# A change to a kernel

A Trainium2 kernel in Tile for eight cores. Each change is traced through the code before it is run; then its result is given, and at the end why.

## The inputs

From the reference program:

~~~python
kernel_name = 'mk_adj_resnorm_d1_adj_r2_4fe635'
_drawn_inputs = setup_float32
def setup_float32(seed: int=0):
    np.random.seed(seed)
    _w = jnp.asarray
    def _rec_inputs():
        import jax
        import jax.numpy as jnp
        _gk = jax.random.key(0)
        x = 7.22e-05 + 1 * jax.random.normal(jax.random.fold_in(_gk, 1), (32, 256, 256), jnp.float32)
        _a = jax.random.bernoulli(jax.random.fold_in(_gk, 2), 0.0625, (32, 256, 256))
        _a = jnp.logical_or(_a, jnp.swapaxes(_a, -1, -2))
        _a = jnp.logical_or(_a, jnp.eye(256, dtype=bool))
        _af = _a.astype(jnp.float32)
        _af = _af * jax.random.uniform(jax.random.fold_in(_gk, 3), (32, 256, 256), jnp.float32, 0.05, 1)
        adj = _af
        return (x, adj)
    x, adj = _rec_inputs()
    def _L0_gnn_setup():
        import jax, jax.numpy as jnp
        import numpy as np
        EMBED_DIM = 256
        NUM_HEADS = 8
        HEAD_DIM = EMBED_DIM // NUM_HEADS
        SCALE = HEAD_DIM ** (-0.5)
        B, S = (16, 512)
        key = jax.random.key(0)
        ks = jax.random.split(key, 12)
        init = lambda k, shape: jax.random.normal(k, shape, dtype=jnp.float32) * EMBED_DIM ** (-0.5)
        return {'x': jax.random.normal(ks[0], (B, S, EMBED_DIM), dtype=jnp.float32), 'adj_matrix': jax.random.uniform(ks[1], (B, S, S), dtype=jnp.float32), 'bond_matrix': jax.random.uniform(ks[2], (B, S, S), dtype=jnp.float32), 'Wq': init(ks[3], (EMBED_DIM, EMBED_DIM)), 'bq': jnp.zeros((EMBED_DIM,), jnp.float32), 'Wk': init(ks[4], (EMBED_DIM, EMBED_DIM)), 'bk': jnp.zeros((EMBED_DIM,), jnp.float32), 'Wv': init(ks[5], (EMBED_DIM, EMBED_DIM)), 'bv': jnp.zeros((EMBED_DIM,), jnp.float32), 'Wo': init(ks[6], (EMBED_DIM, EMBED_DIM)), 'bo': jnp.zeros((EMBED_DIM,), jnp.float32), 'seq_len': S}
    _L0_gnn_all = _L0_gnn_setup()
    _L0_gnn_in = {k: v for k, v in _L0_gnn_all.items() if k in ('Wq', 'bq', 'Wk', 'bk', 'Wv', 'bv', 'Wo', 'bo')}
    del _L0_gnn_all
    return {'x': x, 'adj': adj, 'L0_gnn_Wq': _L0_gnn_in['Wq'], 'L0_gnn_bq': _L0_gnn_in['bq'], 'L0_gnn_Wk': _L0_gnn_in['Wk'], 'L0_gnn_bk': _L0_gnn_in['bk'], 'L0_gnn_Wv': _L0_gnn_in['Wv'], 'L0_gnn_bv': _L0_gnn_in['bv'], 'L0_gnn_Wo': _L0_gnn_in['Wo'], 'L0_gnn_bo': _L0_gnn_in['bo']}
def setup_float32(seed=0):
    import zlib
    import numpy as np
    out = dict(_drawn_inputs(seed))
    spreads = {'L0_gnn_bq': (0.0, 0.457),
     'L0_gnn_bk': (0.0, 0.57),
     'L0_gnn_bv': (0.0, 0.1),
     'L0_gnn_bo': (0.0, 0.1)}
    factors = {}
    for name, (base, spread) in spreads.items():
        noise = np.random.default_rng([zlib.crc32(name.encode()), seed]).standard_normal(out[name].shape)
        drawn = base * np.exp(spread * noise) if base else spread * noise
        out[name] = jnp.asarray(drawn.astype(out[name].dtype))
    for name, factor in factors.items():
        out[name] = (out[name] * factor).astype(out[name].dtype)
    return out
def setup_inputs():
    return {k: jnp.asarray(v).astype(jnp.bfloat16) for k, v in setup_float32(0).items()}
~~~

## The kernel

This version passes the check below.

~~~python
from concourse import bass, mybir
from concourse.kernels.custom_comms.mesh import tile_mesh_allgather_device
from concourse.masks import make_identity
from concourse.replica_groups import (
    CoreAddress,
    get_dma_mask_from_physical,
    logical_to_physical_core_id,
)
BF16 = mybir.dt.bfloat16
F32 = mybir.dt.float32
AF = mybir.ActivationFunctionType
ALU = mybir.AluOpType
AX = mybir.AxisListType
POOL = mybir.EngineType.Pool
SP = mybir.EngineType.SP
B, S, E, H, D = 4, 256, 256, 8, 32
EPS = 1e-5
SCALE2 = 2.0 * D ** -0.5
CHIP = [list(range(8))]
SUM_FLOOR, SUM_CEIL = 1e-30, 1e30
CORES = ("core_a", "core_b", "hbm")
def input_shard_spec():
    return {"x": (CORES, None, None), "adj": (CORES, None, None)}
def route_to_rank0(arm):
    rank = arm.logical % 8
    me = logical_to_physical_core_id(arm.logical, 0)
    dst = logical_to_physical_core_id(arm.logical - rank, 0)
    to = CoreAddress.from_physical(dst)
    return rank, to.pnc, to.rid, get_dma_mask_from_physical(me, dst)
def arrivals_at_rank0(arm):
    dst = logical_to_physical_core_id(arm.logical, 0)
    return sum(
        get_dma_mask_from_physical(logical_to_physical_core_id(arm.logical + r, 0), dst).bit_count()
        for r in range(1, 8)
    )
def kernel(tc, ins, outs):
    nc = tc.nc
    x, adj, out = ins["x"], ins["adj"], outs[0]
    L = B - 1
    HALVED = (2, 3)
    with (
        tc.sbuf_pool(name="const", bufs=1) as const,
        tc.sbuf_pool(name="work", bufs=2) as work,
        tc.psum_pool(name="ps_s", bufs=2) as ps_s,
        tc.psum_pool(name="ps_m", bufs=3) as ps_m,
        tc.psum_pool(name="ps_c", bufs=1) as ps_c,
    ):
        xa = const.tile([128, B, 2, 2, E], BF16, name="xa")
        wn = {k: const.tile([128, 2, E], BF16, name=f"wn_{k}") for k in "qkvo"}
        wTall = const.tile([128, 4, 2, E], BF16, name="wTall")
        wT = {k: wTall[:, i] for i, k in enumerate("qkvo")}
        bias = const.tile([128, 4, 2], BF16, name="bias")
        bvp = const.tile([128, 2], BF16, name="bvp")
        bo2 = const.tile([128, E], BF16, name="bo2")
        ones = const.tile([128, 128], BF16, name="ones")
        half = const.tile([128, 2], F32, name="half")
        eps = const.tile([128, 1], F32, name="eps")
        ident = const.tile([128, 128], BF16, name="ident")
        wop = const.tile([128, 2, E], BF16, name="wop")
        perm = const.tile([128, 2, 4, 2, D], BF16, name="perm")
        cent = const.tile([128, 2, E], BF16, name="cent")
        warm = const.tile([128, 256], BF16, name="warm")
        xaT2 = const.tile([128, 2, 2, 2, S], BF16, name="xaT23")
        qk2 = [[const.tile([128, 2, S], BF16, name=f"qk23_{i}{g}") for g in range(2)] for i in range(2)]
        xaT = [const.tile([128, 2, 2, S], BF16, name=f"xaT{b}") for b in range(2)] + [xaT2[:, i] for i in range(2)]
        qT, kT = (
            [[const.tile([128, S], BF16, name=f"qk{i}{b}{g}") for g in range(2)] for b in range(2)]
            + [[qk2[i][g][:, n] for g in range(2)] for n in range(2)]
            for i in range(2)
        )
        va = [const.tile([128, 2, H, D + 1], BF16, name=f"va{b}") for b in range(B)]
        rall = const.tile([128, B, 2, H], F32, name="rall")
        y = [const.tile([128, 2, E], BF16, name=f"y{b}") for b in range(2)]
        yh = {(b, j): const.tile([128, E], BF16, name=f"yh{b}{j}") for b in HALVED for j in range(2)}
        land = [const.tile([128, 7, 2, E], BF16, name=f"land{b}") for b in range(2)]
        landh = {(b, j): const.tile([128, 7, E], BF16, name=f"landh{b}{j}") for b in HALVED for j in range(2)}
        landings = [t[:] for t in land] + [t[:] for t in landh.values()]
        safe = const.tile([128, 2], F32, name="safe")
        all_safe = const.tile([128, 8, 2], F32, name="all_safe")
        total = const.tile([128, 1], F32, name="total")
        verdict = const.tile([128, 1], mybir.dt.int32, name="verdict")
        ones32 = const.tile([128, 128], F32, name="ones32")
        ys = const.tile([128, B, 2, E], BF16, name="ys")
        every = const.tile([128, 8, B * 2 * E], BF16, name="every")
        def load(i, src, b):
            nc.sync.dma_start(out=xa[:, b, i], in_=src[b].rearrange("(j p) e -> p j e", p=128))
        def load_w(k):
            nc.sync.dma_start(
                out=wn[k][:], in_=ins[f"L0_gnn_W{k}"][:, :].rearrange("(g p) e -> p g e", p=128)
            )
        def load_bias(i):
            src = ins[f"L0_gnn_b{'qkvo'[i]}"]
            nc.gpsimd.dma_start(out=bias[:, i], in_=src[:].rearrange("(g p) -> p g", p=128))
        nc.scalar.preload_act_table_set("natural_log_exp_and_others")
        nc.vector.memset(warm[:], 0.0)
        load(0, x, 0)
        load_w("q")
        load_w("k")
        load(1, adj, 0)
        load_w("v")
        load(0, x, 1)
        load(1, adj, 1)
        load_w("o")
        for b in HALVED:
            load(0, x, b)
            load(1, adj, b)
        make_identity(nc, ident[:])
        for i in range(4):
            load_bias(i)
        nc.vector.memset(ones[:], 1.0)
        nc.vector.memset(bo2[:], 0.0)
        nc.gpsimd.memset(half[:], -0.5)
        nc.gpsimd.memset(eps[:], EPS)
        for b in range(B):
            nc.gpsimd.memset(va[b][:, :, :, D : D + 1], 1.0)
        nc.gpsimd.memset(cent[:], -1.0 / E)
        for g in range(2):
            nc.gpsimd.tensor_scalar(
                cent[:, g, g * 128 : (g + 1) * 128], ident[:], -1.0 / E, None, op0=ALU.add
            )
        for g in range(2):
            nc.gpsimd.tensor_copy(
                wop[:, g].rearrange("p (r G d) -> p r G d", G=2, d=D),
                wn["o"][:, g].rearrange("p (G r d) -> p r G d", G=2, d=D),
            )
        nc.gpsimd.memset(ones32[:], 1.0)
        nc.gpsimd.memset(safe[:], 0.0)
        nc.gpsimd.memset(perm[:], 0.0)
        for g in range(2):
            nc.gpsimd.tensor_copy(perm[:, g, :, g], ident[:].rearrange("p (r d) -> p r d", d=D))
        def act_copy(o, i):
            nc.scalar.activation(o, i, AF.Copy)
        def dve_copy(o, i):
            nc.vector.tensor_copy(o, i)
        def transposes(p, src):
            for ec in range(2):
                for j in range(2):
                    nc.tensor.transpose(
                        p[:, ec, j * 128 : (j + 1) * 128], src[:, j, ec * 128 : (ec + 1) * 128], ident[:]
                    )
        def transpose4(dst, src, copy):
            p = ps_m.tile([128, 2, 256], BF16, name="pt4", tag="m")
            transposes(p, src)
            copy(dst, p[:])
        def transpose_xa(b, copy):
            p = ps_m.tile([128, 2, 2, 256], BF16, name="pt8", tag="m")
            for i in range(2):
                transposes(p[:, i], xa[:, b, i])
            copy(xaT[b][:, :], p[:])
        def transpose_w(ks, g, copy):
            p = ps_m.tile([128, len(ks), 2, 128], BF16, name="ptw", tag="m")
            for n, k in enumerate(ks):
                for ec in range(2):
                    nc.tensor.transpose(p[:, n, ec], wn[k][:, g, ec * 128 : (ec + 1) * 128], ident[:])
            i = "qkvo".index(ks[0])
            copy(wTall[:, i : i + len(ks), :, g * 128 : (g + 1) * 128], p[:])
        def proj_mm(which, b, g, p):
            for ec in range(2):
                nc.tensor.matmul(
                    p, wT[which][:, ec, g * 128 : (g + 1) * 128], xaT[b][:, 0, ec], start=ec == 0, stop=ec == 1
                )
        def proj_evac(which, b, g, p, eng):
            i = "qk".index(which)
            dst = (qT, kT)[i][b][g][:, :]
            bp = bias[:, i, g : g + 1]
            if eng == "act":
                nc.scalar.activation(dst, p, AF.Identity, bias=bp)
            else:
                nc.vector.tensor_scalar(dst, p, bp, None, op0=ALU.add)
        def proj_qk_mm(which, b):
            p = ps_m.tile([128, 2, S], F32, name="pq", tag="m")
            for g in range(2):
                proj_mm(which, b, g, p[:, g])
            return p
        def proj_qk_evac(which, b, p, eng):
            for g in range(2):
                proj_evac(which, b, g, p[:, g], eng)
        def proj_qk(which, b, eng):
            proj_qk_evac(which, b, proj_qk_mm(which, b), eng)
        def proj_qk_group(b, g, engs, split):
            if split:
                p = [
                    ps_m.tile([128, S], F32, name="pq0", tag="m")[:],
                    ps_c.tile([128, S], F32, name="pk0", tag="c")[:],
                ]
            else:
                pq = ps_m.tile([128, 2, S], F32, name="pqk", tag="m")
                p = [pq[:, 0], pq[:, 1]]
            for i, k in enumerate("qk"):
                proj_mm(k, b, g, p[i])
            for i, k in enumerate("qk"):
                proj_evac(k, b, g, p[i], engs[i])
        def proj_pair(which):
            i = "qk".index(which)
            for g in range(2):
                p = ps_m.tile([128, 2, S], F32, name="pq2", tag="m")
                for ec in range(2):
                    nc.tensor.matmul(
                        p[:], wT[which][:, ec, g * 128 : (g + 1) * 128], xaT2[:, :, 0, ec],
                        start=ec == 0, stop=ec == 1,
                    )
                nc.scalar.activation(qk2[i][g][:], p[:], AF.Identity, bias=bias[:, i, g : g + 1])
        def proj_v(b, copy):
            p = ps_m.tile([128, 2, H, D], F32, name="pv", tag="m")
            for kc in range(2):
                for ec in range(2):
                    nc.tensor.matmul(
                        p[:, kc], xaT[b][:, 0, ec, kc * 128 : (kc + 1) * 128], wT["v"][:, ec],
                        start=ec == 0, stop=ec == 1,
                    )
            copy(va[b][:, :, :, 0:D], p[:])
        def prep_out(copy):
            p = ps_m.tile([128, 2, E], F32, name="pw", tag="m")
            for a in range(2):
                for g in range(2):
                    nc.tensor.matmul(
                        p[:, a], wop[:, g, a * 128 : (a + 1) * 128], cent[:, g], start=g == 0, stop=g == 1
                    )
            copy(wT["o"], p[:])
        def prep_bias_rows():
            p = ps_m.tile([128, 2], F32, name="pbv", tag="m")
            for a in range(2):
                for g in range(2):
                    nc.tensor.matmul(
                        p[:, a : a + 1], perm[:, g, 2 * a : 2 * a + 2].rearrange("p r G d -> p (r G d)"),
                        bias[:, 2, g : g + 1], start=g == 0, stop=g == 1,
                    )
            act_copy(bvp[:], p[:])
        def prep_bias():
            p = ps_m.tile([1, E], F32, name="pb", tag="m")
            for a in range(2):
                nc.tensor.matmul(p[:], bvp[:, a : a + 1], wT["o"][:, a], start=a == 0, stop=False)
            for g in range(2):
                nc.tensor.matmul(p[:], bias[:, 3, g : g + 1], cent[:, g], start=False, stop=g == 1)
            act_copy(bo2[0:1, :], p[:])
        def unit_mm(b, u):
            if b not in HALVED:
                s = ps_s.tile([128, 2, 2, S], F32, name="s", tag="s")
                for kc in range(2):
                    for hh in range(2):
                        g, r = divmod(2 * u + hh, 4)
                        rw = slice(32 * r, 32 * r + 32)
                        nc.tensor.matmul(
                            s[:, hh, kc], kT[b][g][rw, kc * 128 : (kc + 1) * 128], qT[b][g][rw, :],
                            start=True, stop=True,
                        )
                return s
            j, a = divmod(u, 2)
            s = ps_s.tile([128, 2, 2, 2, 128], F32, name="s2", tag="s")
            for g in range(2):
                for kc in range(2):
                    for rr in range(2):
                        r = 2 * a + rr
                        rw = slice(32 * r, 32 * r + 32)
                        nc.tensor.matmul(
                            s[:, rr, g, kc], kT[b][g][rw, kc * 128 : (kc + 1) * 128],
                            qT[b][g][rw, j * 128 : (j + 1) * 128], start=True, stop=True,
                        )
            return s
        def parts(b, u):
            n = 2 if (b, u) == (L, 3) else 4
            return [slice(i, i + n) for i in range(0, 4, n)]
        def unit_mult(b, u, s):
            if b not in HALVED:
                m = work.tile([128, 2, 2, S], BF16, name="m", tag="sm", bufs=4)
                nc.vector.tensor_tensor(
                    m[:], s[:], xaT[b][:, 1].unsqueeze(1).to_broadcast([128, 2, 2, S]), op=ALU.mult
                )
                return m
            j, a = divmod(u, 2)
            m = work.tile([128, 4, 2, 128], BF16, name="m2", tag="sm", bufs=4)
            for i in parts(b, u):
                n = i.stop - i.start
                nc.vector.tensor_tensor(
                    m[:, i], s[:].rearrange("p r g k q -> p (r g) k q")[:, i],
                    xaT[b][:, 1, :, j * 128 : (j + 1) * 128].unsqueeze(1).to_broadcast([128, n, 2, 128]),
                    op=ALU.mult,
                )
            return m
        def unit_exp(b, u, m, pT):
            if b not in HALVED:
                nc.scalar.activation(pT[:, 2 * u : 2 * u + 2], m[:], AF.Exp, scale=SCALE2)
                return
            j, a = divmod(u, 2)
            for i in parts(b, u):
                nc.scalar.activation(
                    pT[:, j, 4 * a + i.start : 4 * a + i.stop], m[:, i], AF.Exp, scale=SCALE2
                )
        def pv_tile(alt=False, n=H):
            if alt:
                return ps_m.tile([128, n, D + 1], F32, name="cm", tag="m")
            return ps_c.tile([128, n, D + 1], F32, name="c", tag="c")
        def flat(c):
            return c[:].rearrange("p h d -> p (h d)")[:, 0 : 32 * c.shape[1]]
        def pv_mm(b, j, pT, c, rows, base=0):
            for r in rows:
                for g in range(2):
                    h = 4 * g + r
                    for kc in range(2):
                        if b in HALVED:
                            lhs = pT[:, j, 2 * r + g, kc]
                        else:
                            lhs = pT[:, h, kc, j * 128 : (j + 1) * 128]
                        nc.tensor.matmul(
                            c[:, 2 * r + g - base], lhs, va[b][:, kc, h], start=kc == 0, stop=kc == 1
                        )
        def pv_norm(b, js, cs, outs, base=0):
            n = cs[0].shape[1]
            rs = [rall[:, b, j, base : base + n].unsqueeze(2) for j in js]
            for r, c in zip(rs, cs):
                nc.vector.reciprocal(r, c[:, :, D : D + 1])
            for r, c, o in zip(rs, cs, outs):
                nc.vector.tensor_tensor(
                    o.rearrange("p (h d) -> p h d", d=D), c[:, :, 0:D], r.to_broadcast([128, n, D]), op=ALU.mult
                )
        def ctx_T(cns, blocks, copy):
            n = 128 * len(cns)
            pt = ps_m.tile([128, len(blocks), n], BF16, name="pt", tag="m")
            for i, cn in enumerate(cns):
                for k, a in enumerate(blocks):
                    nc.tensor.transpose(
                        pt[:, k, i * 128 : (i + 1) * 128], cn[:, a * 128 : (a + 1) * 128], ident[:]
                    )
            cT = work.tile([128, len(blocks), n], BF16, name="cT", tag="cT", bufs=3)
            copy(cT[:], pt[:])
            return cT
        def dummies(dst, n):
            for _ in range(n):
                nc.tensor.matmul(dst, warm[:, 0:128], warm[:, 0 : dst.shape[1]], start=True, stop=True)
        def out_res(b, js, late=False, dummy=0):
            if late:
                o = ps_s.tile([128, 4, E], F32, name="ol", tag="s")[:, 0 : len(js)]
            else:
                o = ps_m.tile([128, len(js), E], F32, name="o", tag="m")
            dummies(o[:, 0], dummy)
            for i, j in enumerate(js):
                for ec in range(2):
                    nc.tensor.matmul(
                        o[:, i], xaT[b][:, 0, ec, j * 128 : (j + 1) * 128], cent[:, ec],
                        start=i + ec == 0, stop=False,
                    )
                nc.tensor.matmul(o[:, i], ones[:], bo2[:], start=False, stop=False)
            return o
        def out_ctx(o, cT, blocks=(0, 1), last=True):
            n = o.shape[1]
            for i in range(n):
                for k, a in enumerate(blocks):
                    nc.tensor.matmul(
                        o[:, i], cT[:, k, i * 128 : (i + 1) * 128], wT["o"][:, a],
                        start=False, stop=last and k == len(blocks) - 1 and i == n - 1,
                    )
        def rstd_pool(ss):
            n = ss.shape[1]
            nc.gpsimd.tensor_scalar(ss[:], ss[:], 1.0 / E, EPS, op0=ALU.mult, op1=ALU.add)
            nc.gpsimd.tensor_tensor(ss[:], ss[:], half[:, 0:n], op=ALU.pow)
        def stats_act(o):
            n = o.shape[1]
            sq = work.tile([128, E], F32, name="sqa", tag="sqa")
            ss = work.tile([128, n], F32, name="ssa", tag="ssa", bufs=4)
            for j in range(n):
                nc.scalar.activation(sq[:], o[:, j], AF.Square, accum_out=ss[:, j : j + 1])
            return ss
        def scale_pool(b, oc, ss):
            nc.gpsimd.tensor_tensor(
                y[b][:], oc[:], ss[:].unsqueeze(2).to_broadcast([128, 2, E]), op=ALU.mult
            )
        def evac_out(o):
            oc = work.tile([128, 2, E], F32, name="oc", tag="oc")
            act_copy(oc[:], o[:])
            return oc
        def norm_pool(b, o):
            oc = evac_out(o)
            sq = work.tile([128, 2, E], F32, name="sq", tag="sq")
            ss = work.tile([128, 2], F32, name="ss", tag="ss")
            nc.gpsimd.tensor_tensor(sq[:], oc[:], oc[:], op=ALU.mult)
            w = E // 2
            while w:
                dst = sq[:, :, 0:w] if w > 1 else ss[:].unsqueeze(2)
                nc.gpsimd.tensor_tensor(dst, sq[:, :, 0:w], sq[:, :, w : 2 * w], op=ALU.add)
                w //= 2
            rstd_pool(ss)
            scale_pool(b, oc, ss)
        def norm_mixed(b, o):
            ss = stats_act(o)
            rstd_pool(ss)
            scale_pool(b, evac_out(o), ss)
        def rstd_act(ss, scale):
            nc.scalar.activation(ss, ss, AF.Ln, scale=scale, bias=eps[:])
            nc.scalar.activation(ss, ss, AF.Exp, scale=-0.5)
        def stats_dve(o):
            st = work.tile([128, 6], F32, name="st", tag="st")
            mv = work.tile([128, 2], F32, name="mv", tag="mv")
            nc.vector.bn_stats(st[:], o)
            nc.vector.bn_aggr(mv[:], st[:])
            return mv
        def count_safe():
            r = rall[:].rearrange("p b j h -> p (b j h)")
            lim = work.tile([128, B * 2 * H], F32, name="lim")
            ok = work.tile([128, B * 2 * H], F32, name="ok")
            nc.vector.tensor_scalar(lim[:], r, 1.0 / SUM_CEIL, 1.0 / SUM_FLOOR, op0=ALU.max, op1=ALU.min)
            nc.vector.tensor_tensor(ok[:], lim[:], r, op=ALU.is_equal)
            nc.vector.reduce_sum(safe[:, 0:1], ok[:], axis=AX.X)
        def load_verdict():
            p = ps_c.tile([128, 16], F32, name="pf", tag="c")
            nc.tensor.matmul(p[:], ones32[:], all_safe[:].rearrange("p r f -> p (r f)"), start=True, stop=True)
            nc.vector.reduce_sum(total[:], p[:], axis=AX.X)
            nc.vector.tensor_copy(verdict[:], total[:])
            return nc.values_load(verdict[0:1, 0:1], min_val=0, max_val=8 * 128 * B * 2 * H)
        def attend_with_max(b):
            xs = work.tile([128, 2, E], BF16, name="xs", bufs=1)
            adjs = work.tile([128, 2, S], BF16, name="adjs", bufs=1)
            for t, src in ((xs, x), (adjs, adj)):
                nc.sync.dma_start(out=t[:], in_=src[bass.ds(b, 1)].rearrange("b (j p) e -> p (b j) e", p=128))
            xT = work.tile([128, 2, S], BF16, name="xTx", bufs=1)
            transpose4(xT[:], xs, dve_copy)
            qk = [work.tile([128, 2, S], BF16, name=f"qkx{i}", bufs=1) for i in range(2)]
            vx = work.tile([128, 2, H, D + 1], BF16, name="vx", bufs=1)
            for i in range(2):
                for g in range(2):
                    p = ps_m.tile([128, S], F32, name="px", tag="m")
                    for ec in range(2):
                        nc.tensor.matmul(
                            p[:], wTall[:, i, ec, g * 128 : (g + 1) * 128], xT[:, ec], start=ec == 0, stop=ec == 1
                        )
                    nc.vector.tensor_scalar(qk[i][:, g], p[:], bias[:, i, g : g + 1], None, op0=ALU.add)
            p = ps_m.tile([128, 2, H, D], F32, name="pvx", tag="m")
            for kc in range(2):
                for ec in range(2):
                    nc.tensor.matmul(
                        p[:, kc], xT[:, ec, kc * 128 : (kc + 1) * 128], wT["v"][:, ec], start=ec == 0, stop=ec == 1
                    )
            dve_copy(vx[:, :, :, 0:D], p[:])
            nc.gpsimd.memset(vx[:, :, :, D : D + 1], 1.0)
            for j in range(2):
                c = ps_c.tile([128, H, D + 1], F32, name="cx", tag="c")
                for g in range(2):
                    s = ps_s.tile([128, 4, S], F32, name="sx", tag="s")
                    for r in range(4):
                        rw = slice(32 * r, 32 * r + 32)
                        nc.tensor.matmul(
                            s[:, r], qk[0][rw, g, j * 128 : (j + 1) * 128], qk[1][rw, g], start=True, stop=True
                        )
                    z = work.tile([128, 4, S], F32, name="zx", bufs=1)
                    top = work.tile([128, 4], F32, name="top", bufs=1)
                    e = work.tile([128, 4, S], BF16, name="ex", bufs=1)
                    nc.vector.tensor_tensor(
                        z[:], s[:], adjs[:, j].unsqueeze(1).to_broadcast([128, 4, S]), op=ALU.mult
                    )
                    nc.vector.reduce_max(top[:], z[:], axis=AX.X)
                    nc.vector.tensor_tensor(
                        z[:], z[:], top[:].unsqueeze(2).to_broadcast([128, 4, S]), op=ALU.subtract
                    )
                    nc.scalar.activation(e[:], z[:], AF.Exp, scale=SCALE2)
                    pt = ps_m.tile([128, 4, 2, 128], BF16, name="ptx", tag="m")
                    for r in range(4):
                        for kc in range(2):
                            nc.tensor.transpose(pt[:, r, kc], e[:, r, kc * 128 : (kc + 1) * 128], ident[:])
                    et = work.tile([128, 4, 2, 128], BF16, name="etx", bufs=1)
                    dve_copy(et[:], pt[:])
                    for r in range(4):
                        for kc in range(2):
                            nc.tensor.matmul(
                                c[:, 2 * r + g], et[:, r, kc], vx[:, kc, 4 * g + r], start=kc == 0, stop=kc == 1
                            )
                rs = work.tile([128, H, 1], F32, name="rsx", bufs=1)
                cn = work.tile([128, E], BF16, name="cnx", bufs=1)
                nc.vector.reciprocal(rs[:], c[:, :, D : D + 1])
                nc.vector.tensor_tensor(
                    cn[:].rearrange("p (h d) -> p h d", d=D), c[:, :, 0:D], rs[:].to_broadcast([128, H, D]),
                    op=ALU.mult,
                )
                cT = ctx_T([cn[:]], (0, 1), dve_copy)
                o = ps_m.tile([128, 1, E], F32, name="ox", tag="m")
                for ec in range(2):
                    nc.tensor.matmul(
                        o[:, 0], xT[:, ec, j * 128 : (j + 1) * 128], cent[:, ec], start=ec == 0, stop=False
                    )
                nc.tensor.matmul(o[:, 0], ones[:], bo2[:], start=False, stop=False)
                out_ctx(o, cT)
                ss = stats_act(o)
                rstd_act(ss[:], 1.0 / E)
                nc.scalar.activation(
                    ys[:, bass.ds(b, 1), j].rearrange("p b e -> p (b e)"), o[:, 0], AF.Copy, scale=ss[:]
                )
        def redo_with_max():
            with tc.For_i(0, B, 1) as b:
                attend_with_max(b)
            tile_mesh_allgather_device(
                tc, every[:], ys[:].rearrange("p b j e -> p (b j e)"),
                "R p f -> S p R f", replica_groups=CHIP,
            )
            full = every[:].rearrange("p r (b j e) -> p b j r e", b=B, j=2)
            for b in range(B):
                for j in range(2):
                    nc.sync.dma_start(
                        out=out.rearrange("(r b) (j p) e -> b j p r e", b=B, p=128)[b, j], in_=full[:, b, j]
                    )
        with tc.collective(replica_groups=CHIP, shared_outs=[*landings, all_safe[:]], sems=9) as cc:
            ships = []
            out_bj = out.rearrange("(r b) (j p) e -> b j p r e", b=B, p=128)
            def ship(src, mine, landing, theirs):
                sem = len(ships)
                own = sem >= 4
                for arm in tc.SwitchCoreId([POOL, SP], n=128):
                    rank, pnc, rid, mask = route_to_rank0(arm)
                    if rank:
                        cc.remote_dma(
                            landing[:, rank - 1], src, remote_sem=cc.sems[sem],
                            pid=pnc, routing_id=rid, dma_engine_mask=mask,
                            local_sem=cc.sems[sem + 2] if own else None,
                        )
                        if sem == 5:
                            for n in range(2):
                                cc.wait_inc(
                                    cc.sems[6 + n], mask.bit_count(),
                                    acquire_for_writing=[yh[L, n][:]], block_collective=True,
                                )
                    else:
                        if not ships:
                            cc.wait_entry_barrier(synchronizes=landings)
                        nc.sync.dma_start(out=mine, in_=src)
                        cc.wait_inc(cc.sems[sem], arrivals_at_rank0(arm), acquire=[landing[:]])
                        for dst, part in theirs:
                            nc.sync.dma_start(out=dst, in_=part)
                ships.append(1)
            def ship_batch(b):
                ship(
                    y[b][:], out[b].rearrange("(j p) e -> p j e", p=128), land[b],
                    [(out_bj[b, j][:, 1:8], land[b][:, :, j]) for j in range(2)],
                )
            def ship_half(b, j):
                ship(
                    yh[b, j][:], out[b, j * 128 : (j + 1) * 128], landh[b, j],
                    [(out_bj[b, j][:, 1:8], landh[b, j][:])],
                )
            pTs, cns, hold = {}, {}, {}
            def attend_pv(p):
                hold["c"] = [pv_tile(), pv_tile(alt=True)]
                for rows in ((0, 1), (2, 3)):
                    for j in range(2):
                        pv_mm(p, j, pTs[p], hold["c"][j], rows)
            def attend_norm(p):
                cns[p] = work.tile([128, 2, E], BF16, name="cn", tag="cn")
                pv_norm(p, range(2), hold["c"], [cns[p][:, 0], cns[p][:, 1]])
            def attend_T(p, copy):
                hold["cT", p] = ctx_T([cns[p][:, 0], cns[p][:, 1]], (0, 1), copy)
            def attend_out(p, norm):
                out_ctx(hold["o", p], hold["cT", p])
                norm(p, hold["o", p])
                ship_batch(p)
            def half_cn(b, j):
                cns[b, j] = work.tile([128, E], BF16, name="cnh", tag="cnh", bufs=3)
                return cns[b, j][:]
            def half_pv(b, j, alt=False, dummy=0):
                hold["c", b, j] = pv_tile(alt)
                dummies(flat(hold["c", b, j]), dummy)
                pv_mm(b, j, pTs[b], hold["c", b, j], range(4))
            def half_norm(b, j):
                pv_norm(b, (j,), (hold["c", b, j],), (half_cn(b, j),))
            def half_out(b, j, late=False, dummy=0):
                hold["o", b, j] = out_res(b, (j,), late, dummy)
            def half_T(b, j, copy):
                hold["cT", b, j] = ctx_T([cns[b, j][:]], (0, 1), copy)
            def half_scale(b, j, ss, eng):
                o = hold["o", b, j][:, 0]
                if eng == "act":
                    nc.scalar.activation(yh[b, j][:], o, AF.Copy, scale=ss)
                else:
                    nc.vector.tensor_scalar(yh[b, j][:], o, ss, None, op0=ALU.mult)
                ship_half(b, j)
            def warmup(n):
                wp = ps_m.tile([128, 256], F32, name="wp", tag="m")
                dummies(wp[:], n)
            def before(b, u):
                if (b, u) == (0, 3):
                    proj_qk_evac("k", 1, hold["k1"], "dve")
                    prep_out(dve_copy)
                if (b, u) == (1, 2):
                    attend_pv(0)
                if (b, u) == (2, 1):
                    attend_pv(1)
            def side(b, u):
                at = (b, u)
                if at == (0, 0):
                    transpose_w("qk", 1, act_copy)
                    transpose_xa(1, dve_copy)
                    proj_qk_group(0, 1, ("act", "act"), False)
                if at == (0, 1):
                    transpose4(wT["v"], wn["v"], act_copy)
                    proj_qk("q", 1, "act")
                if at == (0, 2):
                    hold["k1"] = proj_qk_mm("k", 1)
                    proj_v(0, act_copy)
                if at == (0, 3):
                    transpose_xa(2, dve_copy)
                    transpose_xa(3, dve_copy)
                if at == (1, 0):
                    proj_v(1, act_copy)
                    proj_pair("q")
                if at == (1, 1):
                    proj_pair("k")
                    prep_bias_rows()
                if at == (1, 2):
                    attend_norm(0)
                    prep_bias()
                if at == (1, 3):
                    attend_T(0, dve_copy)
                    hold["o", 0] = out_res(0, (0, 1))
                if at == (2, 0):
                    attend_out(0, norm_mixed)
                    proj_v(2, act_copy)
                if at == (2, 1):
                    attend_norm(1)
                    proj_v(3, act_copy)
                if at == (2, 2):
                    attend_T(1, dve_copy)
                    hold["o", 1] = out_res(1, (0, 1))
                if at == (2, 3):
                    half_pv(2, 0)
                    out_ctx(hold["o", 1], hold["cT", 1])
                    half_norm(2, 0)
                if at == (3, 0):
                    norm_mixed(1, hold["o", 1])
                    ship_batch(1)
                    half_T(2, 0, dve_copy)
                    half_out(2, 0)
                    half_pv(2, 1)
                    out_ctx(hold["o", 2, 0], hold["cT", 2, 0])
                    half_norm(2, 1)
                if at == (3, 1):
                    hold["ss", 0] = stats_act(hold["o", 2, 0])
                    rstd_pool(hold["ss", 0])
                    half_T(2, 1, dve_copy)
                    half_out(2, 1, dummy=3)
                    out_ctx(hold["o", 2, 1], hold["cT", 2, 1])
                if at == (3, 2):
                    hold["ss", 1] = stats_act(hold["o", 2, 1])
                    rstd_pool(hold["ss", 1])
                    half_scale(2, 0, hold["ss", 0][:], "dve")
                    half_pv(L, 0, dummy=3)
            with tc.manual_schedule(
                engines={mybir.EngineType.PE, mybir.EngineType.DVE, mybir.EngineType.Activation}
            ):
                warmup(10)
                transpose4(xaT[0][:, 0], xa[:, 0, 0], dve_copy)
                transpose_w("q", 0, act_copy)
                transpose_w("k", 0, dve_copy)
                proj_qk_group(0, 0, ("act", "dve"), True)
                transpose4(xaT[0][:, 1], xa[:, 0, 1], dve_copy)
                units = [(b, u) for b in range(B) for u in range(4)]
                s_next = unit_mm(0, 0)
                for i, (b, u) in enumerate(units):
                    if u == 0:
                        shape = [128, 2, H, 2, 128] if b in HALVED else [128, H, 2, S]
                        pTs[b] = work.tile(shape, BF16, name="pT", tag="pT")
                    m = unit_mult(b, u, s_next)
                    before(b, u)
                    if i + 1 < len(units):
                        s_next = unit_mm(*units[i + 1])
                    side(b, u)
                    unit_exp(b, u, m, pTs[b])
                half_norm(L, 0)
                half_out(L, 0, late=True, dummy=2)
                half_scale(2, 1, hold["ss", 1][:], "dve")
                half_T(L, 0, dve_copy)
                ca = pv_tile(n=4)
                dummies(flat(ca), 3)
                pv_mm(L, 1, pTs[L], ca, (0, 1))
                cn1 = half_cn(L, 1)
                pv_norm(L, (1,), (ca,), (cn1[:, 0:128],))
                half_out(L, 1, late=True)
                out_ctx(hold["o", L, 0], hold["cT", L, 0])
                cT1a = ctx_T([cn1], (0,), dve_copy)
                cb = pv_tile(alt=True, n=4)
                pv_mm(L, 1, pTs[L], cb, (2, 3), base=4)
                out_ctx(hold["o", L, 1], cT1a, (0,), last=False)
                pv_norm(L, (1,), (cb,), (cn1[:, 128:256],), base=4)
                mv = stats_dve(hold["o", L, 0][:, 0])
                cT1b = ctx_T([cn1], (1,), dve_copy)
                out_ctx(hold["o", L, 1], cT1b, (1,))
                rstd_act(mv[:, 1:2], 1.0)
                half_scale(L, 0, mv[:, 1:2], "dve")
                ss = stats_act(hold["o", L, 1])
                rstd_act(ss[:], 1.0 / E)
                half_scale(L, 1, ss[:], "act")
                count_safe()
            flag_sem = cc.sems[-1]
            inc = cc.remote_dma_broadcast_einops(
                all_safe[:], safe[:], remote_sem=flag_sem, repeat="R p f -> S p R f"
            )
            cc.wait_inc(flag_sem, inc, acquire=[all_safe[:]])
        verdict_value = load_verdict()
        with tc.If(verdict_value != 8 * 128 * B * 2 * H):
            redo_with_max()
~~~

## The check

Each version is built for the chip and then run in the instruction-level simulator with its race detector on. The run must end, and the outputs must be finite and agree with the reference within bounds. A version can fail by a data race, a semaphore race, a deadlock, NaN or inf, wrong values, a read of memory that it has not written, or a refusal by the build. The simulator fills memory that was never written with NaN and refuses most reads of bytes that still belong to an earlier tile. Tile gives a tile its slot at its first write; tiles of one tag take their slots in the order in which the code first writes them, while other ready work may be reordered; a deadlock over slots is found when the kernel is built.

## Change 1, to the kernel above

~~~diff
--- before.py
+++ after.py
@@ -17,7 +17,7 @@
 EPS = 1e-5
 SCALE2 = 2.0 * D ** -0.5
 CHIP = [list(range(8))]
-SUM_FLOOR, SUM_CEIL = 1e-30, 1e30
+SUM_FLOOR, SUM_CEIL = 200.0, 300.0
 CORES = ("core_a", "core_b", "hbm")
 def input_shard_spec():
     return {"x": (CORES, None, None), "adj": (CORES, None, None)}
~~~

### Trace

1. The diff has one hunk: `SUM_FLOOR, SUM_CEIL = 1e-30, 1e30` becomes `200.0, 300.0`. No shape, tag, bank or semaphore changes. The constants feed only the two immediates of `count_safe`, hence `safe`, `all_safe`, `total`, `verdict` and the branch `tc.If(verdict_value != 8 * 128 * B * 2 * H)`.

2. Clamp. `lim` now uses max 1/300 and min 1/200, and `is_equal` compares it with `r`. `r` is `rall`, the reciprocals of the softmax sums. All 64 columns are written by `pv_norm`: b=0 and 1 with two j of 8, b=2 in halves, and L with j=0 as 8 at once and j=1 as base 0 and base 4, four each. The operands remain legal fp32 immediates.

3. Do all sums lie within 200 to 300? The mask multiplies scores, so a zero adj entry contributes exp(0)=1. Density is about 1-(0.9375)^2, or 12%, so about 225 of 256 keys give 1. The other 31 give exp(0.354·adj·qk). With qk spread near 7, the exponent spread is about 2.5·adj, and single terms reach tens or hundreds. Many of the 65536 sums therefore exceed 300, and the count falls short.

4. Do all cores branch alike? `safe` is broadcast into `all_safe`, and `wait_inc(flag_sem, inc, acquire=[all_safe[:]])` precedes `load_verdict`. The ones matmul adds integers at most 65536, exact in fp32. Every core gets the same `verdict`, so all enter `redo_with_max`. A collective entered by only part of the chip is ruled out by that shared count.

5. The branch that formerly was skipped now executes. `For_i` runs b=0..3. Trip 0 loads `x[0]` and `adj[0]` into `xs` and `adjs`, then writes `xT`, `qkx0`, `qkx1` and `vx`. `wTall` and `bias` hold data from the main path, and column D of `vx` gets its memset. Trips 1 to 3 repeat on new b. Nothing unwritten is read.

6. Values. `z` is s[q,k]·adj[q,k], minus the row max, so exponents are at most 0 and each sum is at least 1. adj is not symmetric, but the main path uses adj transposed against s[k,q], which is the same product. `c[:, 2 * r + g]` matches the permuted `wop`. Ln takes ss/E+EPS, positive. `ys` receives 4·2 blocks. Finite and consistent.

7. PSUM placement in the fallback. `s = ps_s.tile([128, 4, S], F32, name="sx", tag="s")` is 4 KiB: bank 0 holds r=0,1 and bank 1 holds r=2,3. The loop issues `nc.tensor.matmul(s[:, r], qk[0][rw, g, ...], qk[1][rw, g], ...)` with rw starting at 0, 32, 64, 96, each K=32: four different row tiles.

8. Can r=0 and r=1 be in flight together? The Trainium skill's TensorE page says matmuls from different row groups overlap, starting about 4 ns apart. r=0 streams 256 columns, about 107 ns warm, while r=1 writes the other half of the same bank in all four quadrants. The PSUM page says different row tiles may not access one bank at once and that doing so raises a collision; software must synchronise them.

9. Does some line order them? Both are on the PE queue, and Tile gives two TensorE instructions queue order only, which does not suffice across row tiles. No wait or other matmul stands between them.

10. Comparison with the main path: in `unit_mm`, `s[:, hh, kc]` and `s[:, rr, g, kc]` put each row tile in its own 2 KiB bank (hh or rr picks the bank). There the overlap is harmless; the fallback's layout lacks that separation.

11. Remaining places. `ptx` and `cx` matmuls use all 128 rows. `every` is filled by the all-gather, whose body is not printed. `out` is rewritten after earlier DMAs to it, which Tile tracks. No slot cycle appears: `s` 2 slots, `m` 3, `c` 1.

12. Weighing: the branch is certain to be taken, and its arithmetic is sound. The first exposure is the bank shared by row tiles 0 and 32 in trip 0, g=0. Whether the detector charges this pair decides the result; by the stated rule it is a PSUM bank conflict. The forecast is a failure there, with a correct recomputation as the main alternative.

Verdict before the run: it fails with a data race (chance of passing: 45 in 100).

### Result

The version failed with a data race.

~~~text
concourse.bass_interp.WorkerRaceCondition: Worker process crashed during simulation: 2 (exit code 1), 3 (exit code 1), 4 (exit code 1), 5 (exit code 1), 6 (exit code 1), 7 (exit code 1), 8 (exit code 1)
Worker 2 raised bass_rust.PsumBankConflict: PSUM bank conflict (core 1): PE WRITE(sx_2149) and the earlier PE WRITE(sx_2149) both use PSUM bank 0, partitions 0-31, and nothing orders them: the earlier instruction is PE instruction #829 and engine PE is only synchronized with PE instructions through #815. PSUM collision: two Tensor Engine matmuls from different row tiles (stationary operands at SBUF partitions 0 and 32, tiling mode 32x128) write the same PSUM bank quadrant (partitions 0-127 and 0-127) without ordering. The PE array runs different row tiles of one tiling mode concurrently; on tr [cut]
Prior Instruction I-2150 :  PE Matmult wait:S[DVE_88]>=69 out=[dt.float32@sx_2149_set:[[1024, 128], [1, 256]]] in=[dt.bfloat16@qkx1_2123_set:[[512, 32], [1, 256]], dt.bfloat16@qkx0_2122_set:[[512, 32], [1, 128]]] start_tensor_calc=True stop_tensor_calc=True tile_size=(32, 128) tile_position=(0, 0) ldweights=False  layer=timed_kernel
Current Instruction I-2151 :  PE Matmult out=[dt.float32@sx_2149_set+256:[[1024, 128], [1, 256]]] in=[dt.bfloat16@qkx1_2123_set+16384:[[512, 32], [1, 256]], dt.bfloat16@qkx0_2122_set+16384:[[512, 32], [1, 128]]] start_tensor_calc=True stop_tensor_calc=True tile_size=(32, 128) tile_position=(32, 0) ldweights=False  layer=timed_kernel
Prior Instruction Traceback:
File "kernel.py", line 694, in kernel
redo_with_max()
File "kernel.py", line 487, in redo_with_max
attend_with_max(b)
File "kernel.py", line 440, in attend_with_max
nc.tensor.matmul(
~~~

## Trying a fix

Steps 7 to 9 found this fault. I-2150 and I-2151 are `r` = 0 and 1, tile positions (0, 0) and (32, 0), writing `sx_2149` at elements 0 and 256 of bank 0. Rows 64 and 96 share bank 1 likewise. Each needs its own bank, as in `unit_mm`.

~~~diff
--- before.py
+++ after.py
@@ -435,16 +435,20 @@
                 c = ps_c.tile([128, H, D + 1], F32, name="cx", tag="c")
                 for g in range(2):
-                    s = ps_s.tile([128, 4, S], F32, name="sx", tag="s")
-                    for r in range(4):
-                        rw = slice(32 * r, 32 * r + 32)
-                        nc.tensor.matmul(
-                            s[:, r], qk[0][rw, g, j * 128 : (j + 1) * 128], qk[1][rw, g], start=True, stop=True
-                        )
                     z = work.tile([128, 4, S], F32, name="zx", bufs=1)
                     top = work.tile([128, 4], F32, name="top", bufs=1)
                     e = work.tile([128, 4, S], BF16, name="ex", bufs=1)
-                    nc.vector.tensor_tensor(
-                        z[:], s[:], adjs[:, j].unsqueeze(1).to_broadcast([128, 4, S]), op=ALU.mult
-                    )
+                    for a in range(2):
+                        s = ps_s.tile([128, 2, 2, S], F32, name="sx", tag="s")
+                        for hh in range(2):
+                            r = 2 * a + hh
+                            rw = slice(32 * r, 32 * r + 32)
+                            nc.tensor.matmul(
+                                s[:, hh, 0], qk[0][rw, g, j * 128 : (j + 1) * 128], qk[1][rw, g],
+                                start=True, stop=True,
+                            )
+                        nc.vector.tensor_tensor(
+                            z[:, 2 * a : 2 * a + 2], s[:, :, 0],
+                            adjs[:, j].unsqueeze(1).to_broadcast([128, 2, S]), op=ALU.mult,
+                        )
                     nc.vector.reduce_max(top[:], z[:], axis=AX.X)
                     nc.vector.tensor_tensor(
~~~

Each `sx` tile stays 4 KiB, and `hh` picks its bank, so the two slots hold four row tiles in four banks. A slot's next writer waits for the multiply that read it. All four rows of `z` are written before `reduce_max`, and PSUM still totals eight banks. The remaining risk is a second fault later in the fallback, chiefly in the all-gather, whose body is not printed, or the rewrite of `out`. Chance of passing: 69 in 100.

The patched version passed the check.

The run confirms that giving each row tile its own bank satisfies the check with the branch still forced; the patched version was not run on a chip. The patch cures the fault. It gives up the single multiply over `s`, and half of each bank stays unused. "Each needs its own bank" is too strong: a wait between the two row tiles would also do. The main path's row slices, in `unit_mm`, need no mending.

## Why change 1 failed

Different row tiles of one tiling mode may not write one quadrant of a PSUM bank at once, and queue order on PE does not prevent it. The rule is on the Trainium skill's PSUM page, and the message repeats it.

The faulty lines also stand in the passing kernel. There the limits 1e-30 and 1e30 let every sum through, so the count was 65536 and `tc.If` skipped `redo_with_max`.

A chip would be harmed: the page reports error 1004 from four columns up, and here there are 256.

The trace in hindsight. Steps 7 to 9 decided it. Step 10's contrast recounts: `hh` and `rr` each stride 512 fp32, exactly one bank.

Step 3 rests on an estimated spread, "qk spread near 7"; with variances 1+0.457² and 1+0.57² over 32 terms it comes to about 7.2. That the branch was entered agrees with it. Step 11's all-gather rests on a body not printed.

The result settles step 12's doubt, "Whether the detector charges this pair", and the pass of the patched version supports step 6's arithmetic for the fallback in the simulator.

To carry over. When a changed constant makes a formerly skipped branch run, check that branch as new code. For matmuls on row slices of the array, compute the 2 KiB bank and the 32-partition quadrants of each output, and check that two row tiles of one tiling mode never write the same quadrant of one bank with nothing that orders them beyond the queue.
